# A change to a kernel

A Trainium2 kernel in raw Bass. Each change is traced through the code before it is run; then its result is given, and at the end why.

## The inputs

From the reference program:

~~~python
kernel_name = 'mk_adj_resnorm_d4_adj_r2_9ef161'
~~~

The reference program's inputs, by name, type and shape:

~~~text
x: float32 [64, 128, 384]
adj: float32 [64, 128, 128]
L0_gnn_W_left: float32 [384, 384]
L0_gnn_b_left: float32 [384]
L0_gnn_W_self: float32 [384, 384]
L0_gnn_b_self: float32 [384]
L0_gnn_W_right: float32 [384, 384]
L0_gnn_b_right: float32 [384]
L0_gnn_gamma: float32 [384]
L0_gnn_beta: float32 [384]
L1_gnn_Wq: float32 [384, 384]
L1_gnn_Wk: float32 [384, 384]
L1_gnn_Wv: float32 [384, 384]
L1_gnn_bv: float32 [384]
L1_gnn_Wo: float32 [384, 384]
L1_gnn_bo: float32 [384]
L2_gnn_W_left: float32 [2, 384, 384]
L2_gnn_W_right: float32 [2, 384, 384]
L2_gnn_W_lin: float32 [2, 384, 384]
L2_gnn_b_lin: float32 [2, 384]
L2_gnn_ln_a: float32 [2, 384]
L2_gnn_ln_b: float32 [2, 384]
L3_gnn_Wl: float32 [2, 384, 384]
L3_gnn_bl: float32 [2, 384]
L3_gnn_Ws: float32 [2, 384, 384]
L3_gnn_bs: float32 [2, 384]
L3_gnn_Wr: float32 [2, 384, 384]
L3_gnn_br: float32 [2, 384]
L3_gnn_ln_w: float32 [2, 384]
L3_gnn_ln_b: float32 [2, 384]
~~~

## The kernel

This version passes the check below. Parts that the changes do not touch are left out, as marked.

~~~python
import concourse.bass as bass
from concourse import mybir
from contextlib import ExitStack
G, N, D = 64, 128, 384
KT = D // 128
U = 4
HEADS, HEAD = 12, 32
HV = HEAD + 1
NB = 13
LO_ROW = 32
NG = 11
fp32 = mybir.dt.float32
# ... lines 13 to 19 left out
def is_live(K, c):
    return not isinstance(K, int) or 0 <= 2 * K + c < G
def steps(eng, body, tail, head=1):
    for c in range(-head, 2 * U):
        body(0, c)
    with eng.Fori(U, LAST - U // 2 + 1, U // 2) as K:
        for c in range(U):
            body(K, c)
    for c in range(U + tail):
        body(LAST, c)
# ... lines 30 to 32 left out
        core = Core(nc, ctx, x_in, adj_in, w_in, bias_in, gain_in)
        digcn(core, 0, x_in, x_in, scratch[0], bias=0, gain=0, closing=True)
        attention(core, 1, scratch[0], scratch[1])
        exp_gnn(core, 2, scratch[1], None, scratch[2], gain=2, bias=5)
        exp_gnn(core, 3, scratch[2], scratch[1], scratch[3], gain=4, bias=6)
        digcn(core, 4, scratch[3], None, scratch[4], bias=7, gain=6, closing=False)
        digcn(core, 5, scratch[4], scratch[3], out, bias=10, gain=8, closing=True)
WEIGHTS = [(0, 3), (3, 4), (7, 3), (10, 3), (13, 3), (16, 3)]
class Core:
    def __init__(self, nc, ctx, x_in, adj_in, w_in, bias_in, gain_in):
        self.nc, self.ctx, self.sems, self.phases_with = nc, ctx, {}, {}
        self.adj_in, self.w_in, self.bias_in, self.gain_in = adj_in, w_in, bias_in, gain_in
        self.ident = self.sb("ident", [128, 128])
# ... lines 46 to 55 left out
        self.banks = [ctx.enter_context(nc.psum_tensor(f"bank{i}", [128, 512], fp32)) for i in range(8)]
    def scalar(self, k):
        return self.scalars[:, k:k + 1]
    def sb(self, name, shape, dt=fp32):
        return self.ctx.enter_context(self.nc.sbuf_tensor(name, shape, dt))
# ... lines 61 to 74 left out
    def split_hi(self, act, n, m):
        act.wait_ge(self.sem(f"w_loaded{m}"), 16 * self.uses(n, m))
        act.activation(self.w_hi[:, n % 2, m], self.w_raw[:, m], ACT.Copy).then_inc(self.sem(f"w_hi{m}"), 1)
    def split_lo(self, pool, n, m):
        pool.wait_ge(self.sem(f"w_hi{m}"), self.uses(n, m))
        pool.tensor_tensor(self.w_lo[:, n % 2, m], self.w_raw[:, m],
                           self.w_hi[:, n % 2, m].bitcast(fp32), ALU.subtract).then_inc(self.sem(f"w_lo{m}"), 1)
# ... lines 82 to 84 left out
FIRST, OTHERS = slice(0, 3), slice(3, NB)
def bias_hi(core, act, raw, rows):
    act.wait_ge(core.sem("bias_clear"), 1 if rows is FIRST else 2)
    for p in (0, LO_ROW):
        act.activation(core.bias[p:p + 1, rows], raw[p:p + 1, rows], ACT.Copy).then_inc(core.sem("bias_hi"), 1)
def bias_lo(core, dve, raw, rows):
    dve.wait_ge(core.sem("bias_hi"), 2 if rows is FIRST else 4)
    p = slice(LO_ROW, LO_ROW + 1)
    dve.tensor_tensor(core.bias[p, rows], raw[p, rows], core.bias[p, rows].bitcast(fp32), ALU.subtract)\
# ... lines 94 to 98 left out
def setup_gpsimd(core, pool):
    s = core.sem
    for t in (core.ident, core.upper, core.lower, core.lowtri):
        pool.memset(t[:, :], 0.0 if t is core.ident else 1.0).then_inc(s("consts"), 1)
    pool.wait_ge(s("consts"), 4)
    for t, op, fill in ((core.ident, ALU.not_equal, 1.0), (core.lowtri, ALU.is_ge, 0.0), (core.lower, ALU.is_gt, 0.0)):
# ... lines 105 to 116 left out
def setup_vector(core, dve, raw):
    for rows in (FIRST, OTHERS):
        dve.memset(core.bias[:, rows].bitcast(fp32), 0.0).then_inc(core.sem("bias_clear"), 1)
# ... lines 120 to 123 left out
class Phase:
    def __init__(self, core, n):
        self.core, self.n, self.used = core, n, set()
# ... lines 127 to 134 left out
    def upto(self, name, K, c, per=1, extra=0):
        if isinstance(K, int):
            c = min(c, G - 1 - 2 * K)
        count = K * (2 * per) + (self.base(name) + c + 1) * per + extra
        return max(count, 0) if isinstance(K, int) else count
    def pairs(self, name, K, c, per=1, extra=0):
        if isinstance(K, int):
            c = min(c, G - 1 - 2 * K)
        count = K * per + (self.base(name) // 2 + c // 2 + 1) * per + extra
        return max(count, 0) if isinstance(K, int) else count
    def moved(self, name, K, c, slots, per):
        count = K * (2 * per // slots) + (self.base(f"{name}{c % slots}") // slots + c // slots + 1) * per
        return max(count, 0) if isinstance(K, int) else count
def mm3(pe, out, lhs, rhs, first, last):
    pe.matmul(out, lhs[0], rhs[0], start=first, stop=False)
    pe.matmul(out, lhs[0], rhs[1], start=False, stop=False)
    return pe.matmul(out, lhs[1], rhs[0], start=False, stop=last)
def tile_of(dram, K, c):
# ... lines 153 to 158 stand in the diff
    S, T, B = ph.sem, ph.upto, ph.moved
    temper = float(D) ** -0.5
    wh, wl = core.w_hi[:, n % 2], core.w_lo[:, n % 2]
    bT, bS, bL, bR, bH, bE, bC = (core.banks[i] for i in range(7))
    with ExitStack() as lc:
        sb = lambda name, shape, dt=fp32: lc.enter_context(nc.sbuf_tensor(f"{name}_{n}", shape, dt))
# ... lines 165 to 167 left out
        xT = [sb(f"xT{i}", [128, 2, KT, N], fp32r) for i in "hl"]
        xT32 = sb("xT32", [128, 2, KT, N])
# ... lines 170 to 183 left out
        MX, NM, ES, DS, RS, RI, DG = range(7)
# ... lines 185 to 188 left out
        with nc.Block() as block:
            @block.sync
            def _(sp):
                if n == 0:
                    setup_sync(core, sp, bias_raw)
                result, event = (o, "o") if closing else (y, "y")
                def body(K, c):
                    if is_live(K, c - 4):
# ... lines 197 to 205 stand in the diff
                        sp.dma_start(adj[:, sl], tile_of(core.adj_in, K, c + 2)).then_inc(S(f"adjacency{sl}"), 16)
                    if isinstance(K, int) and K == 0 and c == 0:
                        if n == 0:
                            sp.dma_start(core.gain[:, :, :], core.gain_in.unsqueeze(0).to_broadcast([128, NG, D]))\
                                .then_inc(core.sem("gain_loaded"), 16)
                        if n + 1 < len(WEIGHTS):
                            core.load_weights(sp, n + 1)
                    if closing and is_live(K, c + 1):
                        sp.wait_ge(S("y"), T("y", K, c + 1 - U))
                        sl = (c + 1) % U
                        sp.dma_start(res[:, sl], tile_of(res_src, K, c + 1)).then_inc(S(f"residual{sl}"), 16)
                steps(sp, body, 4, head=3)
# ... lines 218 to 220 left out
            def _(pe):
                pe.wait_ge(core.sem("consts"), 8 + len(SCALARS))
                def project(K, bank, m, c):
# ... lines 224 to 228 left out
                    for kt in range(KT):
                        last = mm3(pe, bank[:, 0:D], [v[:, c % 2, kt] for v in xT],
                                   [wh[:, m, kt], wl[:, m, kt]], False, kt == KT - 1)
                    return last
                def body(K, c):
                    if is_live(K, c):
                        pe.wait_ge(S("xT32"), T("xT32", K, c))
                        pe.wait_ge(S("exp"), T("exp", K, c - 1))
                        for kt in range(KT):
                            last = pe.matmul(bS[:, 0:N], xT32[:, c % 2, kt], xT32[:, c % 2, kt],
                                             start=kt == 0, stop=kt == KT - 1)
                        last.then_inc(S("scores"), 1)
                        pe.wait_ge(S("xT_lo"), T("xT_lo", K, c))
                        pe.wait_ge(S("hL_lo"), T("hL_lo", K, c - 1))
                        project(K, bL, 0, c).then_inc(S("hL_ps"), 1)
                    if is_live(K, c - 1):
                        pe.wait_ge(S("delta"), T("delta", K, c - 1))
                        pe.wait_ge(S("eT"), T("eT", K, c - 2))
                        pe.transpose(bE[:, 0:N], delta[:, (c - 1) % 2], core.ident[:, :]).then_inc(S("eT_ps"), 1)
# ... lines 248 to 261 stand in the diff
                    if is_live(K, c - 1):
                        pe.wait_ge(S("eT_lo"), T("eT_lo", K, c - 1))
                        pe.wait_ge(S("hL_lo"), T("hL_lo", K, c - 1))
                        pe.wait_ge(S("hR_lo"), T("hR_lo", K, c - 1))
                        pe.wait_ge(S("z"), T("z", K, c - 2))
                        mm3(pe, bC[:, 0:D], [v[:, 0] for v in eTs], [v[:, (c - 1) % 2] for v in hL], True, False)
                        mm3(pe, bC[:, 0:D], [v[:, 1] for v in eTs], [v[:, (c - 1) % 2] for v in hR], False, True)\
                            .then_inc(S("ctx"), 1)
                steps(pe, body, 1)
            @block.scalar
            def _(act):
                if n == 0:
                    setup_scalar(core, act, bias_raw)
                def body(K, c):
# ... lines 276 to 278 left out
                    if is_live(K, c):
# ... lines 280 to 283 left out
                        act.activation(hL[0][:, c % 2], bL[:, 0:D], ACT.Copy).then_inc(S("hL_hi"), 1)
                    if is_live(K, c - 2):
                        act.wait_ge(S("nmr"), T("nmr", K, c - 2))
                        act.activation(t[:, (c - 2) % 2], z[:, (c - 2) % 2], ACT.Identity, bias=col(c - 2, NMR),
                                       scale=col(c - 2, RSTD)).then_inc(S("t"), 1)
                    if is_live(K, c - 1):
                        act.wait_ge(S("eT"), T("eT", K, c - 1))
                        act.activation(eTs[0][:, :, :], eT[:, :, :], ACT.Copy).then_inc(S("eT_hi"), 1)
                    if is_live(K, c):
# ... lines 293 to 301 stand in the diff
                        act.activation(o[:, (c - 3) % 2], y[:, (c - 3) % 2], ACT.Identity, bias=col(c - 3, NMR2),
                                       scale=col(c - 3, RSTD2)).then_inc(S("o"), 1)
                    if is_live(K, c):
                        act.wait_ge(S("self_ps"), T("self_ps", K, c))
                        act.wait_ge(S("diag"), T("diag", K, c))
                        act.wait_ge(S("z"), T("z", K, c - 2))
                        act.activation(selfp[:, c % 2], bH[:, 0:D], ACT.Copy, scale=col(c, DG)).then_inc(S("self"), 1)
                steps(act, body, 3)
            @block.gpsimd
            def _(pool):
                if n == 0:
                    setup_gpsimd(core, pool)
                def body(K, c):
# ... lines 315 to 320 left out
                    if is_live(K, c - 3) and closing:
                        pool.wait_ge(S("agg2"), T("agg2", K, c - 3))
                        pool.tensor_tensor(col(c - 3, VE2), col(c - 3, AG2 + 1), core.scalar(EPS_OUTER), ALU.add).then_inc(S("veps2"), 1)
                        pool.wait_ge(S("veps2"), T("veps2", K, c - 3))
                        pool.tensor_tensor(col(c - 3, RSTD2), col(c - 3, VE2), core.scalar(INV_SQRT), ALU.pow).then_inc(S("rstd2"), 1)
                    if is_live(K, c - 1):
# ... lines 327 to 332 stand in the diff
                        tt = t[:, (c - 2) % 2]
                        pool.tensor_tensor(tt, tt, core.gain[:, gain], ALU.mult).then_inc(S("gained"), 1)
                        pool.wait_ge(S("gained"), T("gained", K, c - 2))
                        pool.tensor_tensor(tt, tt, core.gain[:, gain + 1], ALU.add).then_inc(S("shifted"), 1)
                steps(pool, body, 3)
            @block.vector
            def _(dve):
                if n == 0:
                    setup_vector(core, dve, bias_raw)
                def body(K, c):
# ... lines 343 to 349 left out
                    if is_live(K, c):
                        dve.wait_ge(S("scores"), T("scores", K, c))
# ... lines 352 to 362 left out
                    if is_live(K, c - 3):
                        dve.wait_ge(S("shifted"), T("shifted", K, c - 3))
                        if closing:
                            dve.wait_ge(S(f"residual{(c - 3) % U}"), B("residual", K, c - 3, U, 16))
                            dve.scalar_tensor_tensor(y[:, (c - 3) % 2], t[:, (c - 3) % 2], 0.0, res[:, (c - 3) % U],
                                                     op0=ALU.max, op1=ALU.add).then_inc(S("y"), 1)
                        else:
                            dve.wait_ge(S(f"stored{(c - 5) % 2}"), B("stored", K, c - 5, 2, 16))
                            dve.tensor_scalar(y[:, (c - 3) % 2], t[:, (c - 3) % 2], 0.0, None, ALU.max).then_inc(S("y"), 1)
                    if is_live(K, c):
                        dve.wait_ge(S("exp"), T("exp", K, c))
                        dve.wait_ge(S(f"adjacency{c % U}"), B("adjacency", K, c, U, 16))
# ... lines 375 to 395 left out
                    if is_live(K, c):
                        dve.wait_ge(S("hL_hi"), T("hL_hi", K, c))
                        dve.tensor_tensor(hL[1][:, c % 2], bL[:, 0:D], hL[0][:, c % 2].bitcast(fp32),
                                          ALU.subtract).then_inc(S("hL_lo"), 1)
# ... lines 400 to 404 left out
                    if is_live(K, c):
                        dve.wait_ge(S("rinv"), T("rinv", K, c))
                        dve.tensor_tensor_reduce(out=dscr[:, :], in0=delta[:, c % 2], in1=core.ident[:, :],
                                                 scale=col(c, RI), scalar=0.0, op0=ALU.mult, op1=ALU.add,
                                                 accum_out=col(c, DG)).then_inc(S("diag"), 1)
                    if is_live(K, c - 3) and closing:
                        dve.wait_ge(S("rstd2"), T("rstd2", K, c - 3))
                        dve.scalar_tensor_tensor(col(c - 3, NMR2), col(c - 3, AG2), -1.0, col(c - 3, RSTD2), op0=ALU.mult,
                                                 op1=ALU.mult).then_inc(S("nmr2"), 1)
                    if is_live(K, c):
# ... lines 415 to 425 stand in the diff
    ph = Phase(core, n)
    S, T, P2, B = ph.sem, ph.upto, ph.pairs, ph.moved
    temper = float(D) ** -0.5
    wh, wl = core.w_hi[:, n % 2], core.w_lo[:, n % 2]
    bG, (bT, bH, bU, bA, bC) = core.banks[0:3], core.banks[3:8]
    GP = 2 * KT
    with ExitStack() as lc:
        sb = lambda name, shape, dt=fp32: lc.enter_context(nc.sbuf_tensor(f"{name}_{n}", shape, dt))
        x = sb("x", [128, U, D])
# ... lines 435 to 440 stand in the diff
        mask = sb("mask", [128, 2, 2, N])
        w = sb("w", [128, 2, N])
        u = sb("u", [128, N])
        e = sb("e", [128, N])
        ea = sb("ea", [128, N])
        eTs = [sb(f"eT{i}", [128, 2, N], fp32r) for i in "hl"]
# ... lines 447 to 454 left out
        def xT_of(c):
            return [v[:, c // 2 % 2, :, c % 2] for v in xT]
        def tiles(bank):
            return bank[:, 0:D].rearrange("p (a b) -> p a b", a=KT)
        def chunk(v, j):
            return v[:, 2 * j:2 * j + 2].rearrange("p a b c -> p (a b c)")
        with nc.Block() as block:
            @block.sync
            def _(sp):
                if n + 1 < len(WEIGHTS):
                    core.load_weights(sp, n + 1)
                result, event = (o, "o") if closing else (y, "y")
                def body(K, c):
                    if is_live(K, c - 4):
# ... lines 469 to 477 stand in the diff
                        sl = (c + 3) % U
                        sp.dma_start(adj[:, sl], tile_of(core.adj_in, K, c + 3)).then_inc(S(f"adjacency{sl}"), 16)
                    if closing and is_live(K, c + 1):
                        sp.wait_ge(S("y"), T("y", K, c + 1 - U))
                        sl = (c + 1) % U
                        sp.dma_start(res[:, sl], tile_of(res_src, K, c + 1)).then_inc(S(f"residual{sl}"), 16)
                steps(sp, body, 4, head=4)
# ... lines 485 to 487 left out
            def _(pe):
# ... lines 489 to 491 left out
                def pair_product(K, c, j):
                    pe.wait_ge(S("g_lo"), P2("g_lo", K, c - 2, per=KT, extra=j - 2))
                    for k in (2 * j, 2 * j + 1):
                        cols = slice(k % KT * 128, (k % KT + 1) * 128)
                        for kt in range(KT):
                            last = mm3(pe, bG[j][:, k % 2 * 2 * N:(k % 2 + 1) * 2 * N],
                                       [wh[:, k // KT, kt, cols], wl[:, k // KT, kt, cols]],
                                       [v[:, c // 2 % 2, kt].rearrange("p a b -> p (a b)") for v in xT],
                                       kt == 0, kt == KT - 1)
                    last.then_inc(S("g_ps"), 1)
                def body(K, c):
                    if c % 2 == 0 and is_live(K, c):
                        pe.wait_ge(S("xT_lo"), T("xT_lo", K, c + 1))
# ... lines 505 to 516 left out
                    if is_live(K, c):
                        xh, xl = xT_of(c)
                        pe.wait_ge(S("h_lo"), T("h_lo", K, c - 1))
                        pe.matmul(bH[:, 0:D], core.ones[:, :], core.bias[:, bias], start=True, stop=False)
                        for kt in range(KT):
                            last = mm3(pe, bH[:, 0:D], [xh[:, kt], xl[:, kt]], [wh[:, 2, kt], wl[:, 2, kt]],
                                       False, kt == KT - 1)
                        last.then_inc(S("h_ps"), 1)
                        pe.wait_ge(S("g_lo"), P2("g_lo", K, c, per=KT))
                        pe.wait_ge(S("w"), T("w", K, c - 1))
                        for kt in range(KT):
                            last = mm3(pe, bU[:, 0:2 * N].rearrange("p (a b) -> p a b", a=2), [xh[:, kt], xl[:, kt]],
                                       [v[:, kt::KT, c % 2] for v in g], kt == 0, kt == KT - 1)
                        last.then_inc(S("u_ps"), 1)
                    if is_live(K, c + 1):
# ... lines 532 to 544 stand in the diff
                def g_hi(K, c, j):
                    if is_live(K, c):
                        act.wait_ge(S("g_ps"), P2("g_ps", K, c, per=KT, extra=j - 2))
                        act.activation(chunk(g[0], j), bG[j][:, :], ACT.Copy).then_inc(S("g_hi"), 1)
                def h_hi(K, c):
                    if is_live(K, c):
                        act.wait_ge(S("h_ps"), T("h_ps", K, c))
                        act.activation(h[0][:, c % 2, 0:D], bH[:, 0:D], ACT.Copy).then_inc(S("h_hi"), 1)
                def body(K, c):
# ... lines 554 to 561 left out
                    if is_live(K, c - 1):
                        act.wait_ge(S("ea"), T("ea", K, c - 1))
                        act.activation(eTs[0][:, (c - 1) % 2], ea[:, :], ACT.Copy).then_inc(S("eT_hi"), 1)
# ... lines 565 to 567 left out
                    if is_live(K, c - 2):
                        act.wait_ge(S("nq"), T("nq", K, c - 2))
                        act.activation(t[:, c % 2], bC[:, 0:D], ACT.Identity, bias=col(c, NQ), scale=col(c, Q))\
                            .then_inc(S("t"), 1)
                    if c % 2 == 1:
                        h_hi(K, c)
                    if is_live(K, c + 1):
# ... lines 575 to 582 stand in the diff
                        act.activation(o[:, (c - 3) % 2], y[:, (c - 3) % 2], ACT.Identity, bias=col(c - 3, NMR2),
                                       scale=col(c - 3, RSTD2)).then_inc(S("o"), 1)
                steps(act, body, 3, head=3)
            @block.gpsimd
            def _(pool):
                def body(K, c):
                    core.next_split(pool, core.split_lo, n, K, c)
                    if is_live(K, c):
                        pool.wait_ge(S(f"adjacency{c % U}"), B("adjacency", K, c, U, 16))
                        pool.wait_ge(S("w"), T("w", K, c - 2))
                        pool.tensor_tensor(mask[:, c % 2, 1], adj[:, c % U], core.upper[:, :], ALU.mult).then_inc(S("mask_r"), 1)
                        pool.wait_ge(S("adjT"), T("adjT", K, c))
                        pool.tensor_tensor(mask[:, c % 2, 0], adjT[:, c % 2], core.lowtri[:, :], ALU.mult).then_inc(S("mask_l"), 1)
                    if is_live(K, c - 2):
                        pool.wait_ge(S("agg"), T("agg", K, c - 2))
                        pool.tensor_tensor(col(c, VE), col(c, AG + 1), core.scalar(UNBIASED), ALU.mult).then_inc(S("var1"), 1)
                        pool.wait_ge(S("var1"), T("var1", K, c - 2))
                        pool.tensor_tensor(col(c, SD), col(c, VE), core.scalar(SQRT), ALU.pow).then_inc(S("sigma"), 1)
                    if is_live(K, c - 1):
                        pool.wait_ge(S("eT_hi"), T("eT_hi", K, c - 1))
                        pool.tensor_tensor(eTs[1][:, (c - 1) % 2], ea[:, :], eTs[0][:, (c - 1) % 2].bitcast(fp32), ALU.subtract).then_inc(S("eT_lo"), 1)
                    if is_live(K, c - 3) and closing:
                        pool.wait_ge(S("agg2"), T("agg2", K, c - 3))
                        pool.tensor_tensor(col(c - 3, VE2), col(c - 3, AG2 + 1), core.scalar(EPS_OUTER), ALU.add).then_inc(S("veps2"), 1)
                        pool.wait_ge(S("veps2"), T("veps2", K, c - 3))
                        pool.tensor_tensor(col(c - 3, RSTD2), col(c - 3, VE2), core.scalar(INV_SQRT), ALU.pow).then_inc(S("rstd2"), 1)
                    if is_live(K, c - 2):
                        pool.wait_ge(S("t"), T("t", K, c - 2))
                        tt = t[:, c % 2]
# ... lines 612 to 618 stand in the diff
                def masked(K, c):
                    if is_live(K, c - 1):
                        dve.wait_ge(S("exp"), T("exp", K, c - 1))
                        dve.wait_ge(S("adjT"), T("adjT", K, c - 1))
                        dve.wait_ge(S("eT_lo"), T("eT_lo", K, c - 2))
                        dve.tensor_tensor(ea[:, :], e[:, :], adjT[:, (c - 1) % 2], ALU.mult).then_inc(S("ea"), 1)
                def ctx_stats(K, c):
# ... lines 626 to 633 left out
                def g_lo(K, c, j):
                    dve.wait_ge(S("g_hi"), P2("g_hi", K, c, per=KT, extra=j - 2))
                    dve.tensor_tensor(chunk(g[1], j), bG[j][:, :], chunk(g[0], j).bitcast(fp32),
                                      ALU.subtract).then_inc(S("g_lo"), 1)
                def body(K, c):
                    if is_live(K, c - 1):
                        dve.wait_ge(S("u_ps"), T("u_ps", K, c - 1))
# ... lines 641 to 651 left out
                    if is_live(K, c - 3):
                        dve.wait_ge(S("shifted"), T("shifted", K, c - 3))
                        if closing:
                            dve.wait_ge(S(f"residual{(c - 3) % U}"), B("residual", K, c - 3, U, 16))
                            dve.scalar_tensor_tensor(y[:, (c - 3) % 2], t[:, (c - 3) % 2], 0.0, res[:, (c - 3) % U],
                                                     op0=ALU.max, op1=ALU.add).then_inc(S("y"), 1)
                        else:
                            dve.wait_ge(S(f"stored{(c - 5) % 2}"), B("stored", K, c - 5, 2, 16))
# ... lines 660 to 689 left out
                    if is_live(K, c):
                        dve.wait_ge(S("h_hi"), T("h_hi", K, c))
                        dve.tensor_tensor(h[1][:, c % 2, 0:D], bH[:, 0:D], h[0][:, c % 2, 0:D].bitcast(fp32),
                                          ALU.subtract).then_inc(S("h_lo"), 1)
                    if is_live(K, c - 3) and closing:
                        dve.wait_ge(S("rstd2"), T("rstd2", K, c - 3))
# ... lines 696 to 704 stand in the diff
    ph = Phase(core, n)
    S, T, B = ph.sem, ph.upto, ph.moved
    scale = float(D) ** -0.5
    R = 128 // HEAD
    wh, wl = core.w_hi[:, n % 2], core.w_lo[:, n % 2]
    banks = core.banks
    eT_banks = banks[4:7]
    bOT, bV, bT, bY = banks[4:8]
    with ExitStack() as lc:
        sb = lambda name, shape, dt=fp32: lc.enter_context(nc.sbuf_tensor(f"{name}_{n}", shape, dt))
        x = sb("x", [128, U, D])
# ... lines 716 to 721 stand in the diff
        e = sb("e", [128, 2, HEADS, N])
        eT = sb("eT", [128, HEADS, N])
        half = sb("half", [128, HEADS, N // 2])
        quarter = sb("quarter", [128, HEADS, N // 4])
        oT = [sb(f"oT{i}", [128, KT, N], fp32r) for i in "hl"]
        y = sb("y", [128, 2, D])
        o = sb("o", [128, 2, D])
        hs = sb("hs", [128, 2, 6, HEADS])
        NM, SUM, ES, RI, EX, RK = range(6)
# ... lines 731 to 734 left out
        def xT_of(c):
            return [t[:, c // 2 % 2, :, c % 2] for t in xT]
        def tiles(bank):
            return bank[:, 0:D].rearrange("p (a b) -> p a b", a=KT)
# ... lines 739 to 743 left out
        with nc.Block() as block:
            @block.sync
            def _(sp):
                core.load_weights(sp, n + 1)
                def body(K, c):
                    if is_live(K, c - 5):
# ... lines 750 to 758 stand in the diff
                        sp.dma_start(adj[:, sl], tile_of(core.adj_in, K, c + 2)).then_inc(S(f"adjacency{sl}"), 16)
                    if is_live(K, c - 1):
                        sp.wait_ge(S("y"), T("y", K, c - 3))
                        sl = (c - 1) % 2
                        sp.dma_start(res[:, sl], tile_of(src, K, c - 1)).then_inc(S(f"resin{sl}"), 16)
                steps(sp, body, 5, head=4)
# ... lines 765 to 767 left out
            def _(pe):
                for m in range(4):
                    pe.wait_ge(core.sem(f"w_lo{m}"), core.uses(n, m))
                def scores(K, c):
                    pe.wait_ge(S("qk"), T("qk", K, c + 1, per=2))
                    pe.wait_ge(S("a_parts"), T("a_parts", K, c - 1, per=R))
                    for ct in range(KT):
                        for r in range(R):
                            rows = slice(r * HEAD, (r + 1) * HEAD)
                            last = pe.matmul(banks[r][:, ct * N:(ct + 1) * N], qk[rows, c // 2 % 2, ct, c % 2],
                                             qk[rows, c // 2 % 2, KT + ct, c % 2], start=True, stop=True)
                    last.then_inc(S("scores"), 1)
                def output_product(K, c):
                    pe.wait_ge(S("oT_lo"), T("oT_lo", K, c))
                    pe.wait_ge(S("y"), T("y", K, c - 1))
                    for kt in range(KT):
                        last = mm3(pe, bY[:, 0:D], [t[:, kt] for t in oT], [wh[:, 3, kt], wl[:, 3, kt]],
                                   kt == 0, kt == KT - 1)
                    last.then_inc(S("y_ps"), 1)
                def transpose_weights(K, c):
                    for b in range(KT):
                        pe.wait_ge(S("norm_parts"), T("norm_parts", K, c, per=R, extra=b - 2))
                        if b == 0:
# ... lines 791 to 798 stand in the diff
                def half_qk(K, c):
                    pe.wait_ge(S("xT_lo"), T("xT_lo", K, later(c)))
                    pe.wait_ge(S("qk"), T("qk", K, c - 1, per=2))
                    for k in range(KT):
                        if k != 1:
                            pe.wait_ge(S("a_parts"), T("a_parts", K, c - 2, per=R, extra=-3 if k == 0 else -2))
                        m, cols = c % 2, slice(k * 128, (k + 1) * 128)
                        for kt in range(KT):
                            last = mm3(pe, banks[k // 2][:, k % 2 * 2 * N:(k % 2 + 1) * 2 * N],
                                       [wh[:, m, kt, cols], wl[:, m, kt, cols]],
                                       [t[:, c // 2 % 2, kt].rearrange("p a b -> p (a b)") for t in xT],
                                       kt == 0, kt == KT - 1)
                        if k != 0:
                            last.then_inc(S("qk_ps"), 1)
                def values(K, c):
                    pe.wait_ge(S("eT_parts"), T("eT_parts", K, c - 1, per=KT, extra=-1))
                    pe.wait_ge(S("xT_lo"), T("xT_lo", K, c))
                    pe.matmul(bV[:, 0:D], core.ones[:, :], core.bias[:, 3], start=True, stop=False)
                    for kt in range(KT):
                        last = mm3(pe, bV[:, 0:D], [t[:, kt] for t in xT_of(c)], [wh[:, 2, kt], wl[:, 2, kt]],
                                   False, kt == KT - 1)
                    last.then_inc(S("v_ps"), 1)
                def weighted_values(K, c):
                    pe.wait_ge(S("eT_parts"), T("eT_parts", K, c, per=KT))
                    pe.wait_ge(S("v"), T("v", K, c))
                    for ct in range(KT):
                        for r in range(R):
                            head = R * ct + r
                            last = pe.matmul(bOT[r * HEAD:(r + 1) * HEAD, ct * N:(ct + 1) * N],
# ... lines 828 to 840 stand in the diff
                    if is_live(K, c - 2):
                        output_product(K, c - 2)
                    if is_live(K, c - 1):
                        transpose_weights(K, c - 1)
                    if is_live(K, c + 2):
                        half_qk(K, c + 2)
                    if is_live(K, c):
# ... lines 848 to 856 stand in the diff
                    act.wait_ge(S("max_parts"), T("max_parts", K, c, per=R, extra=r - 3))
                    for i in range(KT * r, KT * (r + 1)):
                        last = act.activation(e[:, c % 2, i], a[:, i], ACT.Exp, bias=hs[:, c % 2, NM, i:i + 1],
                                              accum_out=hs[:, c % 2, ES, i:i + 1])
                    last.then_inc(S("exp_parts"), 1)
                def body(K, c):
                    core.next_split(act, core.split_hi, n, K, c)
                    if is_live(K, c - 1):
                        act.wait_ge(S("v_ps"), T("v_ps", K, c - 1))
                        act.activation(v[:, (c - 1) % 2], bV[:, 0:D], ACT.Copy).then_inc(S("v"), 1)
                    if is_live(K, c - 2):
# ... lines 868 to 875 stand in the diff
                    if is_live(K, c - 1):
                        for b in range(KT):
                            act.wait_ge(S("eT_ps_parts"), T("eT_ps_parts", K, c - 1, per=KT, extra=b - 2))
                            act.activation(eT[:, 4 * b:4 * b + 4], eT_banks[b][:, :].rearrange("p (a b) -> p a b", a=4),
                                           ACT.Copy).then_inc(S("eT_parts"), 1)
                    if is_live(K, c):
                        exp_part(K, c, 2)
                        exp_part(K, c, 3)
                    if is_live(K, c + 2):
                        act.wait_ge(S("qk_ps"), T("qk_ps", K, c + 2, per=2, extra=-1))
                        act.activation(qk_blocks(c + 2, 0, 2), banks[0][:, :], ACT.Copy).then_inc(S("qk"), 1)
                        act.wait_ge(S("qk_ps"), T("qk_ps", K, c + 2, per=2))
                        act.activation(qk_blocks(c + 2, 2, 1), banks[1][:, 0:2 * N], ACT.Copy).then_inc(S("qk"), 1)
                steps(act, body, 4, head=4)
            @block.gpsimd
            def _(pool):
                def body(K, c):
                    core.next_split(pool, core.split_lo, n, K, c)
                    if is_live(K, c - 1):
                        m = hs[:, (c - 1) % 2]
                        pool.wait_ge(S("rkeep"), T("rkeep", K, c - 1))
                        for r in range(R):
                            part = slice(KT * r, KT * (r + 1))
# ... lines 899 to 901 left out
                    if is_live(K, c - 3):
                        pool.wait_ge(S("nmr2"), T("nmr2", K, c - 3))
                        pool.wait_ge(S(f"stored{(c - 5) % 2}"), B("stored", K, c - 5, 2, 16))
                    if is_live(K, c - 2):
                        pool.wait_ge(S(f"resin{c % 2}"), B("resin", K, c - 2, 2, 16))
# ... lines 907 to 911 left out
                    if is_live(K, c):
                        pool.wait_ge(S("a_parts"), T("a_parts", K, c, per=R))
# ... lines 914 to 922 left out
                steps(pool, body, 4)
            @block.vector
            def _(dve):
                def body(K, c):
                    if is_live(K, c - 2):
                        dve.wait_ge(S("oT_hi"), T("oT_hi", K, c - 2))
                        dve.tensor_tensor(oT[1][:, :, :], tiles(bOT), oT[0][:, :, :].bitcast(fp32),
# ... lines 930 to 936 stand in the diff
                        dve.wait_ge(S(f"adjacency{c % U}"), B("adjacency", K, c, U, 16))
                        dve.wait_ge(S("exp_parts"), T("exp_parts", K, c - 1, per=R))
                        dve.wait_ge(S("half"), T("half", K, c - 1))
                        for r in range(R):
                            part = slice(KT * r, KT * (r + 1))
                            dve.scalar_tensor_tensor(a[:, part], tiles(banks[r]), scale,
                                                     adj[:, c % U].unsqueeze(1).to_broadcast([128, KT, N]),
                                                     op0=ALU.mult, op1=ALU.add).then_inc(S("a_parts"), 1)
                            dve.wait_ge(S("a_parts"), T("a_parts", K, c, per=R, extra=r - 3))
# ... lines 946 to 961 left out
                    if is_live(K, c):
                        dve.wait_ge(S("exp_parts"), T("exp_parts", K, c, per=R))
                        dve.reciprocal(m[:, RI], m[:, ES]).then_inc(S("rinv"), 1)
                        dve.wait_ge(S("sum"), T("sum", K, c))
                        dve.tensor_tensor(m[:, EX], m[:, SUM], m[:, NM], ALU.logical_or).then_inc(S("extreme"), 1)
                        dve.wait_ge(S("extreme"), T("extreme", K, c))
                        dve.wait_ge(S("rinv"), T("rinv", K, c))
                        dve.scalar_tensor_tensor(m[:, RK], m[:, EX], 0.0, m[:, RI], op0=ALU.not_equal, op1=ALU.mult)\
                            .then_inc(S("rkeep"), 1)
                    if is_live(K, c - 2):
# ... lines 972 to 977 stand in the diff
    import concourse.bacc as _bacc
    from concourse import mybir as _mybir
    from concourse.bass_utils import run_bass_kernel_spmd as _run
    i = {k: _np.ascontiguousarray(v) for k, v in inputs.items()}
    mats = [i["L0_gnn_W_left"].T, i["L0_gnn_W_self"].T, i["L0_gnn_W_right"].T,
            i["L1_gnn_Wq"].T, i["L1_gnn_Wk"].T, i["L1_gnn_Wv"].T, i["L1_gnn_Wo"].T]
# ... lines 984 to 988 left out
    rows = [i["L0_gnn_b_left"], i["L0_gnn_b_self"], i["L0_gnn_b_right"], i["L1_gnn_bv"], i["L1_gnn_bo"],
            i["L2_gnn_b_lin"][0], i["L2_gnn_b_lin"][1]]
    for l in range(2):
        rows += [i["L3_gnn_bl"][l], i["L3_gnn_bs"][l], i["L3_gnn_br"][l]]
# ... lines 993 to 998 left out
    arrays = {"x": i["x"], "adj": i["adj"], "weights": w, "bias_rows": _np.stack(rows), "gain_rows": _np.stack(gains)}
# ... lines 1000 to 1006 left out
~~~

## The check

Each version is built for the chip and then run in the instruction-level simulator with its race detector on. The run must end, and the outputs must be finite and agree with the reference within bounds. A version can fail by a data race, a semaphore race, a deadlock, NaN or inf, wrong values, a read of memory that it has not written, or a refusal by the build. The simulator fills memory that was never written with NaN and refuses most reads of bytes that still belong to an earlier tile.

## Change 1, to the kernel above

~~~diff
--- before.py
+++ after.py
@@ -153,6 +153,12 @@
     if isinstance(K, int):
         return dram[2 * K + c]
     return dram[bass.ds(K * 2 + c, 1)].rearrange("a p d -> (a p) d")
+def load_blocks(sp, x, dram, K, c, landed):
+    graph = tile_of(dram, K, c)
+    blocks = graph.rearrange("(a i) (k b j) -> b i k a j", a=4, b=4, k=KT)
+    for b in range(4):
+        rows = slice(32 * b, 32 * (b + 1))
+        sp.dma_start(x[rows].rearrange("p (k a j) -> p k a j", k=KT, a=4), blocks[b]).then_inc(landed, 16)
 def digcn(core, n, x_src, res_src, dst, bias, gain, closing):
     nc = core.nc
     ph = Phase(core, n)
@@ -197,9 +203,9 @@
                         sp.wait_ge(S(event), T(event, K, c - 4))
                         sp.dma_start(tile_of(dst, K, c - 4), result[:, c % 2]).then_inc(S(f"stored{c % 2}"), 16)
                     if is_live(K, c + 3):
-                        sp.wait_ge(S("xT_ps"), T("xT_ps", K, c + 3 - U))
+                        sp.wait_ge(S("xT32"), T("xT32", K, c + 3 - U))
                         sl = (c + 3) % U
-                        sp.dma_start(x[:, sl], tile_of(x_src, K, c + 3)).then_inc(S(f"loaded{sl}"), 16)
+                        load_blocks(sp, x[:, sl], x_src, K, c + 3, S(f"loaded{sl}"))
                     if is_live(K, c + 2):
                         sp.wait_ge(S("delta"), T("delta", K, c + 2 - U))
                         sl = (c + 2) % U
@@ -248,14 +254,6 @@
                     if is_live(K, c):
                         pe.wait_ge(S("hR_lo"), T("hR_lo", K, c - 1))
                         project(K, bR, 2, c).then_inc(S("hR_ps"), 1)
-                    if is_live(K, c + 1):
-                        pe.wait_ge(S(f"loaded{(c + 1) % U}"), B("loaded", K, c + 1, U, 16))
-                        pe.wait_ge(S("xT_lo"), T("xT_lo", K, c))
-                        pe.wait_ge(S("xT32"), T("xT32", K, c))
-                        for kt in range(KT):
-                            last = pe.transpose(bT[:, kt * N:(kt + 1) * N], x[:, (c + 1) % U, kt * 128:(kt + 1) * 128],
-                                                core.ident[:, :])
-                        last.then_inc(S("xT_ps"), 1)
                     if is_live(K, c):
                         pe.wait_ge(S("self"), T("self", K, c - 1))
                         project(K, bH, 1, c).then_inc(S("self_ps"), 1)
@@ -293,9 +291,9 @@
                         act.wait_ge(S("hR_ps"), T("hR_ps", K, c))
                         act.activation(hR[0][:, c % 2], bR[:, 0:D], ACT.Copy).then_inc(S("hR_hi"), 1)
                     if is_live(K, c + 1):
-                        act.wait_ge(S("xT_ps"), T("xT_ps", K, c + 1))
-                        act.activation(xT[0][:, (c + 1) % 2], bT[:, 0:D], ACT.Copy).then_inc(S("xT_hi"), 1)
-                        act.activation(xT32[:, (c + 1) % 2], bT[:, 0:D], ACT.Copy).then_inc(S("xT32"), 1)
+                        act.wait_ge(S("xT32"), T("xT32", K, c + 1))
+                        act.wait_ge(S("self_ps"), T("self_ps", K, c - 1))
+                        act.activation(xT[0][:, (c + 1) % 2], xT32[:, (c + 1) % 2], ACT.Copy).then_inc(S("xT_hi"), 1)
                     if is_live(K, c - 3) and closing:
                         act.wait_ge(S("nmr2"), T("nmr2", K, c - 3))
                         act.wait_ge(S(f"stored{(c - 5) % 2}"), B("stored", K, c - 5, 2, 16))
@@ -327,6 +325,10 @@
                         pool.wait_ge(S("eT_hi"), T("eT_hi", K, c - 1))
                         pool.tensor_tensor(eTs[1][:, :, :], eT[:, :, :], eTs[0][:, :, :].bitcast(fp32),
                                            ALU.subtract).then_inc(S("eT_lo"), 1)
+                    if is_live(K, c + 1):
+                        pool.wait_ge(S("xT_hi"), T("xT_hi", K, c + 1))
+                        pool.tensor_tensor(xT[1][:, (c + 1) % 2], xT32[:, (c + 1) % 2], xT[0][:, (c + 1) % 2].bitcast(fp32),
+                                           ALU.subtract).then_inc(S("xT_lo"), 1)
                     if is_live(K, c - 2):
                         pool.wait_ge(S("t"), T("t", K, c - 2))
                         pool.wait_ge(core.sem("gain_loaded"), 16)
@@ -415,11 +417,12 @@
                         dve.wait_ge(S("hR_hi"), T("hR_hi", K, c))
                         dve.tensor_tensor(hR[1][:, c % 2], bR[:, 0:D], hR[0][:, c % 2].bitcast(fp32),
                                           ALU.subtract).then_inc(S("hR_lo"), 1)
-                    if is_live(K, c + 1):
-                        dve.wait_ge(S("xT32"), T("xT32", K, c + 1))
-                        dve.tensor_tensor(xT[1][:, (c + 1) % 2], bT[:, 0:D], xT[0][:, (c + 1) % 2].bitcast(fp32),
-                                          ALU.subtract).then_inc(S("xT_lo"), 1)
-                steps(dve, body, 3)
+                    if is_live(K, c + 2):
+                        dve.wait_ge(S(f"loaded{(c + 2) % U}"), B("loaded", K, c + 2, U, 64))
+                        dve.wait_ge(S("scores"), T("scores", K, c))
+                        dve.wait_ge(S("xT_lo"), T("xT_lo", K, c))
+                        dve.transpose(xT32[:, c % 2].rearrange("p a b -> p (a b)"), x[:, (c + 2) % U]).then_inc(S("xT32"), 1)
+                steps(dve, body, 3, head=2)
 def exp_gnn(core, n, x_src, res_src, dst, gain, bias):
     nc = core.nc
     closing = res_src is not None
@@ -435,6 +438,7 @@
         res = sb("res", [128, U, D]) if closing else None
         adj = sb("adj", [128, U, N])
         xT = [sb(f"xT{i}", [128, 2, KT, 2, N], fp32r) for i in "hl"]
+        xT32 = sb("xT32", [128, KT, N])
         g = [sb(f"g{i}", [128, GP, 2, N], fp32r) for i in "hl"]
         h = [sb(f"h{i}", [128, 2, D + 2], fp32r) for i in "hl"]
         adjT = sb("adjT", [128, 2, N])
@@ -469,9 +473,9 @@
                         sp.wait_ge(S(event), T(event, K, c - 4))
                         sp.dma_start(tile_of(dst, K, c - 4), result[:, c % 2]).then_inc(S(f"stored{c % 2}"), 16)
                     if is_live(K, c + 4):
-                        sp.wait_ge(S("xT_ps"), T("xT_ps", K, c + 4 - U))
+                        sp.wait_ge(S("xT32"), T("xT32", K, c + 4 - U))
                         sl = (c + 4) % U
-                        sp.dma_start(x[:, sl], tile_of(x_src, K, c + 4)).then_inc(S(f"loaded{sl}"), 16)
+                        load_blocks(sp, x[:, sl], x_src, K, c + 4, S(f"loaded{sl}"))
                     if is_live(K, c + 3):
                         sp.wait_ge(S("mask_r"), T("mask_r", K, c + 3 - U))
                         sp.wait_ge(S("adjT_ps"), T("adjT_ps", K, c + 3 - U))
@@ -532,13 +536,6 @@
                         pe.wait_ge(S(f"adjacency{(c + 1) % U}"), B("adjacency", K, c + 1, U, 16))
                         pe.wait_ge(S("adjT"), T("adjT", K, c))
                         pe.transpose(bA[:, 0:N], adj[:, (c + 1) % U], core.ident[:, :]).then_inc(S("adjT_ps"), 1)
-                    if is_live(K, c + 3):
-                        pe.wait_ge(S(f"loaded{(c + 3) % U}"), B("loaded", K, c + 3, U, 16))
-                        pe.wait_ge(S("xT_lo"), T("xT_lo", K, c + 2))
-                        for kt in range(KT):
-                            last = pe.transpose(bT[:, kt * N:(kt + 1) * N], x[:, (c + 3) % U, kt * 128:(kt + 1) * 128],
-                                                core.ident[:, :])
-                        last.then_inc(S("xT_ps"), 1)
                 steps(pe, body, 2, head=3)
             @block.scalar
             def _(act):
@@ -575,8 +572,9 @@
                         act.wait_ge(S("adjT_ps"), T("adjT_ps", K, c + 1))
                         act.activation(adjT[:, (c + 1) % 2], bA[:, 0:N], ACT.Copy).then_inc(S("adjT"), 1)
                     if is_live(K, c + 3):
-                        act.wait_ge(S("xT_ps"), T("xT_ps", K, c + 3))
-                        act.activation(xT_of(c + 3)[0], tiles(bT), ACT.Copy).then_inc(S("xT_hi"), 1)
+                        act.wait_ge(S("xT32"), T("xT32", K, c + 3))
+                        act.wait_ge(S("u_ps"), T("u_ps", K, c - 1))
+                        act.activation(xT_of(c + 3)[0], xT32[:, :, :], ACT.Copy).then_inc(S("xT_hi"), 1)
                     if is_live(K, c - 3) and closing:
                         act.wait_ge(S("nmr2"), T("nmr2", K, c - 3))
                         act.wait_ge(S(f"stored{(c - 5) % 2}"), B("stored", K, c - 5, 2, 16))
@@ -612,7 +610,11 @@
                         pool.tensor_tensor(tt, tt, core.gain[:, gain], ALU.mult).then_inc(S("gained"), 1)
                         pool.wait_ge(S("gained"), T("gained", K, c - 2))
                         pool.tensor_tensor(tt, tt, core.gain[:, gain + 1], ALU.add).then_inc(S("shifted"), 1)
-                steps(pool, body, 3, head=2)
+                    if is_live(K, c + 3):
+                        pool.wait_ge(S("xT_hi"), T("xT_hi", K, c + 3))
+                        pool.tensor_tensor(xT_of(c + 3)[1], xT32[:, :, :], xT_of(c + 3)[0].bitcast(fp32), ALU.subtract)\
+                            .then_inc(S("xT_lo"), 1)
+                steps(pool, body, 3, head=3)
             @block.vector
             def _(dve):
                 dve.memset(h[0][:, :, D:D + 2].bitcast(fp32), 1.0).then_inc(core.sem("ones_columns"), 1)
@@ -696,9 +698,9 @@
                         dve.scalar_tensor_tensor(col(c - 3, NMR2), col(c - 3, AG2), -1.0, col(c - 3, RSTD2), op0=ALU.mult,
                                                  op1=ALU.mult).then_inc(S("nmr2"), 1)
                     if is_live(K, c + 3):
-                        dve.wait_ge(S("xT_hi"), T("xT_hi", K, c + 3))
-                        dve.tensor_tensor(xT_of(c + 3)[1], tiles(bT), xT_of(c + 3)[0].bitcast(fp32), ALU.subtract)\
-                            .then_inc(S("xT_lo"), 1)
+                        dve.wait_ge(S(f"loaded{(c + 3) % U}"), B("loaded", K, c + 3, U, 64))
+                        dve.wait_ge(S("xT_lo"), T("xT_lo", K, c + 2))
+                        dve.transpose(xT32[:, :, :].rearrange("p a b -> p (a b)"), x[:, (c + 3) % U]).then_inc(S("xT32"), 1)
                 steps(dve, body, 3, head=3)
 def attention(core, n, src, dst):
     nc = core.nc
@@ -716,6 +718,7 @@
         res = sb("res", [128, 2, D])
         adj = sb("adj", [128, U, N])
         xT = [sb(f"xT{i}", [128, 2, KT, 2, N], fp32r) for i in "hl"]
+        xT32 = sb("xT32", [128, KT, N])
         qk = sb("qk", [128, 2, 2 * KT, 2, N])
         v = sb("v", [128, 2, D])
         a = sb("a", [128, HEADS, N])
@@ -750,9 +753,9 @@
                         sp.wait_ge(S("o"), T("o", K, c - 5))
                         sp.dma_start(tile_of(dst, K, c - 5), o[:, (c - 5) % 2]).then_inc(S(f"stored{(c - 5) % 2}"), 16)
                     if is_live(K, c + 4):
-                        sp.wait_ge(S("xT_ps"), T("xT_ps", K, c + 4 - U))
+                        sp.wait_ge(S("xT32"), T("xT32", K, c + 4 - U))
                         sl = (c + 4) % U
-                        sp.dma_start(x[:, sl], tile_of(src, K, c + 4)).then_inc(S(f"loaded{sl}"), 16)
+                        load_blocks(sp, x[:, sl], src, K, c + 4, S(f"loaded{sl}"))
                     if is_live(K, c + 2):
                         sp.wait_ge(S("a_parts"), T("a_parts", K, c + 2 - U, per=R))
                         sl = (c + 2) % U
@@ -791,8 +794,6 @@
                             pe.wait_ge(S("oT_lo"), T("oT_lo", K, c - 1))
                         if b == 1:
                             pe.wait_ge(S("v"), T("v", K, c))
-                        if b == 2:
-                            pe.wait_ge(S("xT_lo"), T("xT_lo", K, c + 4))
                         for i in range(4):
                             last = pe.transpose(eT_banks[b][:, i * N:(i + 1) * N], e[:, c % 2, 4 * b + i], core.ident[:, :])
                         last.then_inc(S("eT_ps_parts"), 1)
@@ -828,13 +829,6 @@
                                              v[:, c % 2, head * HEAD:(head + 1) * HEAD], eT[:, KT * r + ct],
                                              start=True, stop=True)
                     last.then_inc(S("oT_ps"), 1)
-                def transpose_x(K, c):
-                    pe.wait_ge(S(f"loaded{c % U}"), B("loaded", K, c, U, 16))
-                    pe.wait_ge(S("eT_parts"), T("eT_parts", K, c - 5, per=KT))
-                    pe.wait_ge(S("xT_lo"), T("xT_lo", K, c - 1))
-                    for kt in range(KT):
-                        last = pe.transpose(bT[:, kt * N:(kt + 1) * N], x[:, c % U, kt * 128:(kt + 1) * 128], core.ident[:, :])
-                    last.then_inc(S("xT_ps"), 1)
                 def body(K, c):
                     if is_live(K, c):
                         scores(K, c)
@@ -848,9 +842,7 @@
                         values(K, c)
                     if is_live(K, c - 1):
                         weighted_values(K, c - 1)
-                    if is_live(K, c + 4):
-                        transpose_x(K, c + 4)
-                steps(pe, body, 2, head=4)
+                steps(pe, body, 2, head=2)
             @block.scalar
             def _(act):
                 def exp_part(K, c, r):
@@ -868,8 +860,9 @@
                         act.wait_ge(S("oT_ps"), T("oT_ps", K, c - 2))
                         act.activation(oT[0][:, :, :], tiles(bOT), ACT.Copy).then_inc(S("oT_hi"), 1)
                     if is_live(K, c + 3):
-                        act.wait_ge(S("xT_ps"), T("xT_ps", K, c + 3))
-                        act.activation(xT_of(c + 3)[0], tiles(bT), ACT.Copy).then_inc(S("xT_hi"), 1)
+                        act.wait_ge(S("xT32"), T("xT32", K, c + 3))
+                        act.wait_ge(S("v_ps"), T("v_ps", K, c - 1))
+                        act.activation(xT_of(c + 3)[0], xT32[:, :, :], ACT.Copy).then_inc(S("xT_hi"), 1)
                     if is_live(K, c):
                         exp_part(K, c, 0)
                         exp_part(K, c, 1)
@@ -930,7 +923,7 @@
                                           ALU.subtract).then_inc(S("oT_lo"), 1)
                     if is_live(K, c + 3):
                         dve.wait_ge(S("xT_hi"), T("xT_hi", K, c + 3))
-                        dve.tensor_tensor(xT_of(c + 3)[1], tiles(bT), xT_of(c + 3)[0].bitcast(fp32), ALU.subtract)\
+                        dve.tensor_tensor(xT_of(c + 3)[1], xT32[:, :, :], xT_of(c + 3)[0].bitcast(fp32), ALU.subtract)\
                             .then_inc(S("xT_lo"), 1)
                     if is_live(K, c):
                         dve.wait_ge(S("scores"), T("scores", K, c))
@@ -972,6 +965,10 @@
                         dve.wait_ge(S("rstd2"), T("rstd2", K, c - 2))
                         dve.scalar_tensor_tensor(col(c, NMR2), col(c, AG2), -1.0, col(c, RSTD2), op0=ALU.mult,
                                                  op1=ALU.mult).then_inc(S("nmr2"), 1)
+                    if is_live(K, c + 4):
+                        dve.wait_ge(S(f"loaded{c % U}"), B("loaded", K, c + 4, U, 64))
+                        dve.wait_ge(S("xT_lo"), T("xT_lo", K, c + 3))
+                        dve.transpose(xT32[:, :, :].rearrange("p a b -> p (a b)"), x[:, c % U]).then_inc(S("xT32"), 1)
                 steps(dve, body, 4, head=4)
 def kernel(**inputs):
     import numpy as _np
~~~

### Trace

1. Hunks in order.
- `load_blocks`: four DMAs of 32 partitions into one x slot, each adding 16 to `loaded{sl}`.
- digcn SP: the reload waits on `xT32`.
- digcn PE: the x transposes into bT go, with their waits on `loaded`, `xT_lo`, `xT32`.
- digcn ACT: xT[0] comes from SBUF xT32, and `self_ps(c-1)` is awaited.
- digcn Pool: makes xT[1].
- digcn DVE: transposes tile c+2 into `xT32[:, c % 2]`, head 2.
- exp_gnn: a single `xT32` [128, 3, 128]; SP, PE, ACT, Pool (head 3) and DVE change alike.
- attention: a single `xT32`, no `transpose_x`, no `b == 2` wait, PE head 2, DVE transposes c+4.

2. Does the layout give x transposed? The source `"(a i) (k b j) -> b i k a j"` puts graph[32a+i, 128k+32b+j] at x[32b+i, 128k+32a+j]. The Trainium skill (VectorE, three transpose paths) gives DVE independently transposed 32×32 blocks. Block (b; k, a) therefore becomes xT32[32b+j, k, 32a+i], which is graph[32a+i, 128k+32b+j]: feature 32b+j of chunk k at node 32a+i. Sample: a=2, i=5, k=1, b=3, j=7 gives node 69, feature 231, and 231-128 = 103 = 96+7. Exactly the operand the PE transpose made. Shapes are [32, 3, 4, 32] on both sides, and the destination steps partitions only in dim 0.

3. Do the `loaded` counts hold? Each load adds 4·16 = 64. `moved` with per=64, slots=4 gives 32K + (base//4 + c//4 + 1)·64. Tile 0: 64. K=4, c+2=2: tile 10, slot 2, 128+64 = 192, its third load. K=30, tile 63 (c=3): 960+64 = 1024 = 16·64. All phases use 64, so bases agree. Could one DMA's partial counts satisfy a wait meant for another? The wait is for all four, and the next load of the slot is issued only after `xT32` of the old tile, which follows that wait. The full count proves all four landed.

4. digcn, x and xT32 reuse. SP body c loads c+3 after `xT32(c-1)`, the last reader of that slot. DVE overwrites tile c's xT32 slot with c+2 after `scores(c)` (PE read) and `xT_lo(c)` (Pool read, itself after `xT_hi(c)`, the ACT read). First trips: body -2 writes tile 0 with past targets, body -1 writes tile 1 with targets equal to base, body 0 writes tile 2 after tile 0's readers. No overlap.

5. digcn, xT reuse. ACT writes tile c+1 over c-1. Readers of c-1 on PE are projections hL, hR, self, in that order; `self_ps(c-1)` is last, and matmuls complete in program order. Pool writes xT[1] after `xT_hi(c+1)`, so it inherits this. The wait replaces the removed `xT_ps` order.

6. Did another access lean on the removed waits? y(c-3) on DVE overwrites y(c-5), read by ACT's o(c-5) at the end of ACT body c-2; formerly `xT32(c)` from ACT covered it. DVE waits for `shifted(c-3)`, which follows `t(c-3)` in ACT body c-1, after that read, including the drain. Banks: bL, bR, bH, bC, bS, bE keep their own waits (`hL_lo`, `hR_lo`, `self`, `z`, `exp`, `eT`). eTs[0]: hL_ps/ctx order lies partly in left-out lines 280 to 283, but nothing removed preceded that write within the body.

7. digcn cycle? DVE body c ends on `xT_lo(c)` from Pool body c-1, which needs `xT_hi(c)` from ACT body c-1, which needs `xT32(c)` from DVE body c-2 and `self_ps(c-2)`. PE body c needs `xT_lo(c)`. Pool body c-1's printed waits reach only DVE body c-1. Each chain goes back a body. SP body c-1 supplies tile c+2 after `o(c-5)` and `y(c-4)`, both earlier. Closed.

8. exp_gnn. DVE writes the single xT32 for c+3 after `xT_lo(c+2)`, behind both readers. ACT writes xT tile c+3 over c-1 after `u_ps(c-1)`; u(c-1) follows h(c-1) on PE and the pair's products through `g_lo`. For c=5, tile 8 replaces tile 4: the pair product of 4/5 ended before u(4). Head 3: DVE, ACT and Pool all handle tile 0 in body -3, in the cycle-free order xT32, xT_hi, xT_lo. In body c ACT's new wait needs only DVE's last instruction of body c, and after it ACT has just o(c-3), which SP wants later. DVE body c needs `xT_lo(c+2)` from Pool body c-1. Loaded tile c+3 comes from SP body c-1, whose residual wait is `y(c-4)`. No cycle.

9. attention. DVE transposes c+4 after its own `xT_lo(c+3)`, whose wait on `xT_hi` covers ACT. ACT overwrites xT of tile c-1 after `v_ps(c-1)`: PE body c-1 runs `half_qk(c+1)` first, and both halves on that pair were issued by then. First trips: xT32(0) in body -4, xT_hi(0) in -3, xT32(1) in -3, xT_lo(1) in -2, then `half_qk(0)` on PE at -2. Bank 6 without the `b == 2` wait is used only by eT; `weighted_values` waited for all `eT_parts` of the previous tile. ACT's eT write is ordered after `weighted_values(c-2)` by `oT_ps(c-2)`, so losing `xT_ps` leaves no gap.

10. Space in attention, where 1,536 B is added. Core: w_raw 18,432, w_hi and w_lo 73,728, gain 16,896, bias 19,968, constants about 2,600, reading shapes from use, as their declarations are left out. Phase: x 6,144, res 3,072, adj 2,048, xT 12,288, xT32 1,536, qk 12,288, v 3,072, a 6,144, e 12,288, eT 6,144, half 3,072, quarter 1,536, oT 3,072, y and o 6,144, hs 576: 79,424. About 211,050 against about 208 KiB. Lines 731 to 734 appear to hold only small statistics, so it fits, narrowly; the exact total cannot be formed.

11. Operands. The transpose is SBUF to SBUF with both dims multiples of 32; Pool reads SBUF only, satisfying its lack of PSUM access; ACT and Pool write fp32r as other passing lines do. 128-byte runs make 384 data descriptors per DMA in each direction, far under the limit.

12. Weighing. The riskiest new access is ACT's write of xT over a tile PE may still read; `self_ps`, `u_ps` and `v_ps` of c-1 close it. The residual doubts are SBUF space in attention and the builder's view of the four-dimensional DMA and fp32 transpose. A pass is forecast.

Verdict before the run: it passes the check (chance of passing: 80 in 100).

### Result

The version passed the check. It also gave the right result on a Trainium2 chip.

## Why change 1 passed

A near version deadlocked:

~~~text
DeadlockException: Deadlock detected!
simulate(): machine quiescent with 12 timeline(s) still parked — deadlock:
  Core 0: PL waits for ACT, ACT waits for DVE, DVE waits for PL.
  The program has branches, so an instruction said to be still to come may never run.
  Core 0: PL is stuck at I-10885 (TensorTensor, kernel.py:601): xT_hi (Sem149) is 198 and must be >= 199. ACT I-10529 (Activation, kernel.py:577) would add 1, but comes 1 instruction after I-10528, where ACT is stuck; 41 more instructions would add to it.
[cut]
~~~

From that version to this one:

~~~diff
--- before.py
+++ after.py
@@ -597,8 +597,4 @@
                         pool.wait_ge(S("var1"), T("var1", K, c - 2))
                         pool.tensor_tensor(col(c, SD), col(c, VE), core.scalar(SQRT), ALU.pow).then_inc(S("sigma"), 1)
-                    if is_live(K, c + 3):
-                        pool.wait_ge(S("xT_hi"), T("xT_hi", K, c + 3))
-                        pool.tensor_tensor(xT_of(c + 3)[1], xT32[:, :, :], xT_of(c + 3)[0].bitcast(fp32), ALU.subtract)\
-                            .then_inc(S("xT_lo"), 1)
                     if is_live(K, c - 1):
                         pool.wait_ge(S("eT_hi"), T("eT_hi", K, c - 1))
@@ -615,4 +611,8 @@
                         pool.wait_ge(S("gained"), T("gained", K, c - 2))
                         pool.tensor_tensor(tt, tt, core.gain[:, gain + 1], ALU.add).then_inc(S("shifted"), 1)
+                    if is_live(K, c + 3):
+                        pool.wait_ge(S("xT_hi"), T("xT_hi", K, c + 3))
+                        pool.tensor_tensor(xT_of(c + 3)[1], xT32[:, :, :], xT_of(c + 3)[0].bitcast(fp32), ALU.subtract)\
+                            .then_inc(S("xT_lo"), 1)
                 steps(pool, body, 3, head=3)
             @block.vector
~~~

In `exp_gnn`, the point most easily broken is the place of `xT_lo` in the Pool body. Pool waits for `T("xT_hi", K, c + 3)`. ACT produces that only after `T("xT32", K, c + 3)`, and DVE issues that transpose last in body c, after its wait for `T("rstd2", K, c - 3)`. Here Pool issues `rstd2` before the `xT_hi` wait, so every link runs forward.

The near version put the `xT_lo` block before the `eT_lo`, `rstd2` and `shifted` blocks. Then Pool held `rstd2(c-3)` behind `xT_hi(c+3)`, ACT held that behind `xT32(c+3)`, and DVE held that behind `rstd2(c-3)`. The message names this ring: PL waits for ACT, ACT for DVE, DVE for PL.

Its count fits. If the count carries over phases, the three earlier ones add 3·64 = 192, so 199 is tile 6 of phase 3, with c = 3. That is the first body in which `is_live(K, c - 3) and closing` holds, in the first closing `exp_gnn`. ACT is likely parked on `xT32`; the message names only the semaphore Pool waits for. The Trainium skill (PSUM, engine vs sequencer instructions) gives the queues of these three engines strict FIFO order, so an increment must not stand behind a wait that depends on it.

The trace in hindsight. The forecast was right. Step 8 decided it, but only in part: it placed ACT's wait behind "DVE's last instruction of body c", yet never followed DVE's `rstd2(c-3)` wait back into the same Pool body, where the near version broke. Step 7 is false in "SP body c-1 supplies tile c+2 after `o(c-5)` and `y(c-4)`": the `y(c-4)` residual wait follows that load, and the last one before it, from body c-2, is `y(c-5)`; the absence of a cycle stands. Step 6 places `o(c-5)` "at the end of ACT body c-2", but the `self` activation follows it there; the order that step 6 needs still holds. Step 10 inferred undeclared shapes and small statistics, and steps 7 and 9 touch bodies with left-out lines. The pass settles the doubts about SBUF space and about the builder accepting the four-dimensional DMA and the fp32 transpose.

To carry over. When a producer and its consumers are moved to other in-order queues, follow the new wait through every engine back to its own queue, and check that each increment needed on the way is issued before it, including those in conditional blocks such as `closing`.
